# A change to a kernel

A Trainium2 kernel in raw Bass. Each change is traced through the code before it is run; then its result is given, and at the end why.

## The inputs

From the reference program:

~~~python
kernel_name = 'mk_early_fusion_d1_tok_img1024_r4_4831ce'
~~~

The reference program's inputs, by name, type and shape:

~~~text
x: float32 [16, 3, 96, 96]
txt: float32 [16, 32, 256]
L0_tok_cls_token: float32 [1, 1, 256]
L0_tok_cls_pos_embedding: float32 [1, 1, 256]
L0_tok_ln1_g: float32 [768]
L0_tok_ln1_b: float32 [768]
L0_tok_W: float32 [768, 256]
L0_tok_bias: float32 [256]
L0_tok_ln2_g: float32 [256]
L0_tok_ln2_b: float32 [256]
L0_attn_wq: float32 [256, 256]
L0_attn_wk: float32 [256, 256]
L0_attn_wv: float32 [256, 256]
L0_ffn_shared_up: float32 [1, 256, 1024]
L0_ffn_shared_down: float32 [1, 1024, 256]
L0_ffn_routed_up: float32 [8, 256, 1024]
L0_ffn_routed_down: float32 [8, 1024, 256]
L0_ffn_router_w: float32 [256, 8]
~~~

## The kernel

This version passes the check below. Parts that the changes do not touch are left out, as marked.

~~~python
from contextlib import ExitStack
import concourse.bass as bass
from concourse import mybir
F32 = mybir.dt.float32
F32R = mybir.dt.float32r
I32 = mybir.dt.int32
U32 = mybir.dt.uint32
ALU = mybir.AluOpType
ACT = mybir.ActivationFunctionType
AX = mybir.AxisListType
P = 128
NB, NPATCH, NTXT, D, F, NE = 16, 36, 32, 256, 1024, 8
SEQ = 1 + NPATCH + NTXT
T = NB * SEQ
PATCH = 768
EPS = 1e-5
KD = D // P
KF = F // P
TOK, NTOK = 96, 6
SHORT = NB * NPATCH % P
TROWS = [SHORT] + [P] * (NB * NPATCH // P)
NPT = len(TROWS)
FIRST = [sum(TROWS[:i]) for i in range(NPT)]
AROWS = [SHORT + 1] + TROWS[1:]
KP = PATCH // P
GB = 4
NG = NB // GB
GT = GB * SEQ
QSCALE = 1.0 / 16.0
NT = -(-T // P)
TPAD = NT * P
ROWS = [min(P, T - P * i) for i in range(NT)]
LAG = 3
SG = 3
NSG = NT // SG
SN = T // NSG
SROWS = [min(P, SN - P * j) for j in range(SG)]
TILES = (2 * T - 1) // P + NE
CAP = -(-T // P)
RING = 4
HB = 5
EW = 2 * KD * F
UPW = KD * F
NX = NE + 1
GROUPS_OF = [-(-min(SN * (q + 1), T) // GT) for q in range(NSG)]
FREE_ROWS = 13
EMPTY_AT = 4
S_VALID, S_RANK, S_THR, S_TILE = 0, NT, NT + NE, NT + NE + CAP
S_TOK = S_TILE + TILES
S_SPARE = S_TOK + NT
S_ONE = S_SPARE + 1
NSMALL = S_ONE + NE
def fusion_layer(nc, patches, txt, cls_token, cls_pos, ln1_gb, tok_w, tok_bias, ln2_g, ln2_b,
# ... lines 54 to 57 left out
    def sb(name, shape, dt=F32, where=ctx, side="left"):
        return where.enter_context(nc.sbuf_tensor(name, shape, dt, side=side))
    def sem(name):
        return ctx.enter_context(nc.semaphore(name))
    xn_d = nc.dram_tensor("normalized_tokens", [T + P, D], F32).ap()
    base_d = nc.dram_tensor("residual_tokens", [T, D], F32).ap()
    with ctx:
        mats = sb("mats", [P, 3, P])
        ident, upper, ones = mats[:, 0, :], mats[:, 1, :], mats[:, 2, :]
        small = sb("small", [P, NSMALL])
        warm = sb("warm", [P, 1])
        half_neg = sb("half_neg", [P, NT])
# ... lines 70 to 93 left out
        tile_from = sb("tile_from", [P, TILES])
        gate = sb("gate", [P, TILES])
        gate_parts = sb("gate_parts", [P, 2, 2 * NT], F32R)
        dest = sb("dest", [P, TILES], I32)
        turning = ExitStack()
        qk = sb("qk", [P, 2, 2, GT], where=turning)
# ... lines 100 to 120 left out
        ring0 = early.enter_context(nc.sbuf_tensor("ring0", [P, 2 * EW], F32))
# ... lines 122 to 169 left out
        shared.close()
        hgT = sb("hgT", [P, 2, 2, KF, P], F32R, side="right")
        ps = ctx.enter_context(nc.psum_tensor("ps", [P, 8, 512], F32))
        patches_in = [sem(f"patches_in{i}") for i in range(NPT)]
# ... lines 174 to 198 left out
        r_sub, r_exp, r_mask, r_prefix, r_tiles = (
            sem(n) for n in ("r_sub", "r_exp", "r_mask", "r_prefix", "r_tiles"))
        r_told, r_table_mm, r_table = sem("r_told"), sem("r_table_mm"), sem("r_table")
        xn_out = [sem(f"xn_out{i}") for i in range(2)]
        base_kept, base_in = sem("base_kept"), [sem(f"base_in{q}") for q in range(NSG)]
        trash_in = sem("trash_in")
        rows_in = [sem(f"rows_in{i}") for i in range(4)]
        p_high = sem("p_high")
        slot_free = sem("slot_free")
        empty_row = sem("empty_row")
        w_in = [sem(f"w_in{i}") for i in range(2)]
        w_free, w_ready = sem("w_free"), sem("w_ready")
        s_up, s_act, s_lo, s_down, s_base = (sem(n) for n in ("s_up", "s_act", "s_lo", "s_down", "s_base"))
# ... lines 212 to 217 left out
        def parts_of(i):
            p, parts = FIRST[i], []
            while p < FIRST[i] + TROWS[i]:
                n = min(NPATCH - p % NPATCH, FIRST[i] + TROWS[i] - p)
                parts.append((p // NPATCH, p % NPATCH, p - FIRST[i], n))
                p += n
            return parts
        def runs_of(i):
            runs = []
            for b, first, row, n in parts_of(i):
                if runs and n == NPATCH and runs[-1][4] == NPATCH:
                    runs[-1][1] += 1
                else:
                    runs.append([b, 1, first, row, n])
            return runs
        LAST_TILE = [max(i for i in range(NPT) if FIRST[i] < GB * NPATCH * (g + 1)) for g in range(NG)]
        NTURN = NG + NPT
        def turned_tile(k):
            return ps[:, k % 2, 0:KD * P].rearrange("p (c t) -> p c t", c=KD)
        def columns(n, b, images, s0, s1):
            return hT_n[:, n, :, SEQ * b:SEQ * (b + images)].rearrange("p c (b s) -> p c b s", s=SEQ)[:, :, :, s0:s1]
        def placings(k, n):
            src = turned_tile(k)
            if k < NG:
                return [(columns(n, GB * k, GB, 1 + NPATCH, SEQ), src.rearrange("p c (b s) -> p c b s", s=NTXT))]
            pairs = []
            for b, images, first, row, rows in runs_of(k - NG):
                pairs.append((columns(n, b, images, 1 + first, 1 + first + rows),
                              src[:, :, row:row + images * rows].rearrange("p c (b s) -> p c b s", s=rows)))
            if k == NG:
                pairs.append((columns(n, 0, NB, 0, 1), src[:, :, SHORT:SHORT + 1].unsqueeze(2).to_broadcast([P, KD, NB, 1])))
            return pairs
        def flat_ps(g, c):
            bank = ((2, 3), (2, 3), (4, 6), (4, 6))[g][c]
            return ps[:, bank, 0:GT]
        LANES, TABLE, TABLE_AT = 128, 256, 16
# ... lines 254 to 256 left out
        def run_steps(eng, step):
            for s in range(-1, 3):
                step(s, s % 2, first=True, x=s >= 0, tr=s >= 0)
            pairs = (TILES - 2 - 3) // 2
            with eng.Fori(0, pairs) as i:
                for c in range(2):
                    step(2 * i + (3 + c), (3 + c) % 2)
            for s in range(3 + 2 * pairs, TILES + 1):
                step(s, s % 2, x=s + 2 < TILES, up=s + 1 < TILES, tr=s < TILES)
        @block.sync
        def _(sp):
            def load_patches(i0, i1):
                for i in range(i0, i1):
                    r = TROWS[i]
                    sp.dma_start(xp[0:r, i, :], patches[FIRST[i]:FIRST[i] + r, :]).then_inc(patches_in[i], 16)
            def load_places(i):
                p, end = FIRST[i] % NPATCH, FIRST[i] % NPATCH + TROWS[i]
                row = 0
                while row < TROWS[i]:
                    n = min(TOK - p, TROWS[i] - row)
                    sp.dma_start(pe[row:row + n, i, :], c_pe[p:p + n, 0, :]).then_inc(pe_in[i], 16)
                    p, row = TOK % NPATCH, row + n
# ... lines 279 to 295 left out
            def place_images(i):
                sp.wait_ge(t_done, i + 1)
                for b, first, row, n in parts_of(i):
                    sp.dma_start(h[1 + first:1 + first + n, b, :], tt[row:row + n, i, :]).then_inc(img_in[i], 16)
            place_images(0)
            sp.dma_start(h[0:1, :, :], tt[SHORT:SHORT + 1, 0:1, :].to_broadcast([1, NB, D])).then_inc(text_in, 16)
            sp.dma_start(small[:, :], c_small).then_inc(consts_in, 16)
            sp.dma_start(rw[:, :, :], router_w.rearrange("(k p) e -> p k e", p=P)).then_inc(router_in, 16)
            for i in range(1, NPT):
# ... lines 305 to 308 left out
            def base_rows(d, q):
                whole, r = SN * q + P * (SG - 1), SROWS[SG - 1]
                return ((d[SN * q:whole, :].rearrange("(i p) d -> p i d", p=P), base[:, SG * q:SG * (q + 1) - 1, :]),
                        (d[whole:whole + r, :], base[0:r, SG * (q + 1) - 1, :]))
            def load_base(q):
                for rows, tiles in base_rows(base_d, q):
                    sp.dma_start(tiles, rows).then_inc(base_in[q], 16)
            def keep_normed(g):
                sp.wait_ge(f_normed, g + 1)
                sp.dma_start(xn_d[GT * g:GT * (g + 1), :].rearrange("(b s) d -> s b d", s=SEQ),
                             hn2[:, g % 2, :, :]).then_inc(xn_out[g % 2], 16)
            def keep_base(g):
                sp.wait_ge(f_base, g + 1)
                sp.dma_start(base_d[GT * g:GT * (g + 1), :].rearrange("(b s) d -> s b d", s=SEQ),
                             h[:, GB * g:GB * (g + 1), :]).then_inc(base_kept, 16)
# ... lines 324 to 334 left out
            def store_base(q):
                sp.wait_ge(s_base, SG * (q + 1))
                for rows, tiles in base_rows(out, q):
                    sp.dma_start(rows, tiles).then_inc(base_out, 16)
            def place_rows(t):
                sp.wait_ge(rows_in[t % 4], 16 * (t // 4 + 1))
                if t >= 2:
                    sp.wait_ge(x_tr, t - 1)
                sp.dma_start(xg[:, t % 2, :], xy_all[:, t, :]).then_inc(x_in[t % 2], 16)
# ... lines 344 to 352 left out
        def _(pool):
            link_count = [0]
            def link(ins):
                link_count[0] += 1
                ins.then_inc(s_pool, 1)
                pool.wait_ge(s_pool, link_count[0])
            def load_weights(n):
                if n < 2 * NX:
                    if n >= 2:
                        pool.wait_ge(w_free, n - 1)
                    pool.dma_start(stage[:, n % 2, :], (w_up, w_dn)[n % 2][n // 2, :, :]).then_inc(w_in[n % 2], 16)
            def tiles_before(x):
                return pool.value_load(tend_int[0:1, x - 1:x], min_val=0, max_val=TILES)
            def split(x, part, c0, c1):
                pool.wait_ge(w_in[part], 16 * (x + 1))
                hi, lo = (ring[:, x % RING, v, UPW * part + c0:UPW * part + c1] for v in range(2))
                link(nc.gpsimd.tensor_scalar(hi, stage[:, part, c0:c1], 1.0, 0.0, ALU.mult, ALU.add))
                return nc.gpsimd.tensor_tensor(lo, stage[:, part, c0:c1], hi.bitcast(F32), ALU.subtract)
            def turn_done(x):
                pool.wait_ge(w_free, 2 * x + 2)
                pool.sem_inc(w_ready, 4)
            def prepare_half(x, part, c0=0, c1=UPW):
                if x > RING and part == 0 and c0 == 0:
                    pool.wait_ge(ffn_done, tiles_before(x - RING) + 1)
                    pool.sem_inc(slot_free, 1)
                elif x in (RING - 1, RING) and part == 0:
                    pool.wait_ge(ffn_done, 1)
                last = split(x, part, c0, c1)
                if c1 < UPW:
                    return
                last.then_inc(w_free, 1)
                if part == 1:
                    turn_done(x)
                load_weights(2 * x + part + 2)
            link(nc.gpsimd.memset(half_neg[:, :], -0.5))
            pool.sem_inc(half_ready, 1)
# ... lines 389 to 392 left out
            def root(o, i, n, done):
                nc.gpsimd.tensor_tensor(o, i, half_neg[0:n, 0:o.shape[-1]], ALU.pow).then_inc(done, 1)
            def make_counters():
                pool.wait_ge(first_in, 32)
                link(nc.gpsimd.memset(same_expert[:, :], 1.0))
                nc.gpsimd.memset(same_expert[:, :].rearrange("p (e n) -> p e n", e=NE)[:, :, 0:1], 0.0)
                nc.gpsimd.memset(told[:, :, :, TILES:].bitcast(F32), 0.0)
                nc.gpsimd.tensor_scalar(counters[:, :, :], mats[:, 1:3, :], 1.0, 0.0, ALU.mult, ALU.add).then_inc(r_counters, 1)
            def attention_root(i):
                pool.wait_ge(a_stats, i + 1)
                r = AROWS[i]
                root(ars[0:r, i:i + 1], amv[0:r, i, 1:2], r, a_rstd)
            def text_root():
                pool.wait_ge(x_stats, 1)
                root(xrs[:, :], xmv[:, :, 1], P, x_rstd)
            def place_rows_of(i):
                pool.wait_ge(pe_in[i], 16 * (1 if i == 0 else 2))
                r = TROWS[i]
                nc.gpsimd.tensor_tensor(pe[0:r, i, :], pe[0:r, i, :], vecs[0:r, 1, :], ALU.add).then_inc(pe_ready, 1)
            def attention_weights():
                pool.wait_ge(attn_w_in, 48)
                nc.gpsimd.tensor_scalar(wqk2[:, 0, :, :, :].rearrange("p w k d -> p (w k d)"),
                                        wqk[:, :, :, :].rearrange("p w k d -> p (w k d)"), 1.0, 0.0, ALU.mult, ALU.add)
                nc.gpsimd.tensor_scalar(wv2[:, 0, :, :].rearrange("p k d -> p (k d)"),
                                        wvs[:, :, :].rearrange("p k d -> p (k d)"), 1.0, 0.0, ALU.mult, ALU.add).then_inc(a_whi, 1)
            def tok_root(i):
                pool.wait_ge(t_stats, i + 1)
                r = TROWS[i]
                root(trs[0:r, i:i + 1], tmv[0:r, i, 1:2], r, t_rstd)
            def tok_root2(i):
                pool.wait_ge(t_stats2, i + 1)
                r, n = TROWS[i], NPT + i
                root(trs[0:r, n:n + 1], tmv[0:r, n, 1:2], r, t_rstd2)
            def flat_root(g):
                pool.wait_ge(f_stats, g + 1)
                root(rs2[:, g, :], mv2[:, g, :, 1], SEQ, f_rstd)
            PIECE = UPW // 4
            def piece(x, n):
                part, k = n // 4, n % 4
                last = split(x, part, PIECE * k, PIECE * (k + 1))
                if k == 3:
                    last.then_inc(w_free, 1)
                    if part == 1:
                        turn_done(x)
                    load_weights(2 * x + part + 2)
            pool.wait_ge(ones_ready, 1)
            tok_root(0)
# ... lines 440 to 491 left out
            def gather_rows(t0, t1):
                for t in range(t0, t1):
                    if t >= 4:
                        pool.wait_ge(rows_in[t % 4], 16 * (t // 4))
                    pool.indirect_dma_start(
                        xy_all[:, t, :], None, xn_d,
                        bass.IndirectOffsetOnAxis(ap=dest[:, t:t + 1].bitcast(U32), axis=0)).then_inc(rows_in[t % 4], 16)
            def add_rows(t0, t1):
                for t in range(t0, t1):
                    if t >= 1:
                        pool.wait_ge(y_out, pool.value_load(additions[0:1, t:t + 1], min_val=16, max_val=16 * TILES))
                        pool.sem_inc(rows_free, 1)
                    pool.wait_ge(y_ready, t + 1)
                    pool.indirect_dma_start(out, bass.IndirectOffsetOnAxis(ap=dest[:, t:t + 1].bitcast(U32), axis=0),
                                            xy_all[:, t, :], None, compute_op=ALU.add).then_inc(y_out, 16)
            pool.wait_ge(r_table, 1)
            pool.wait_ge(trash_in, 32)
            for n in range(2):
# ... lines 510 to 517 left out
            prepare_half(3, 1)
            pool.wait_ge(base_out, 16 * 2 * NSG)
            pool.wait_ge(r_additions, 1)
            gather_rows(13, 15)
# ... lines 522 to 549 left out
        def _(act):
# ... lines 551 to 554 left out
            def tok_norm(i):
                act.wait_ge(t_shift, i + 1)
                r = TROWS[i]
                nc.scalar.activation(xp[0:r, i, :], xp[0:r, i, :], ACT.Identity, bias=tnb[0:r, i:i + 1],
                                     scale=trs[0:r, i:i + 1]).then_inc(t_normed, 1)
            def tok_turned(i):
                act.wait_ge(t_tr, i + 1)
                if i >= 2:
                    act.wait_ge(t_mm, i - 1)
                r = TROWS[i]
                for c in range(KP if i else KP // 2):
                    last = nc.scalar.activation(xT[:, i % 2, c, 0:r],
                                                ps[:, 2 + 4 * (i % 2) + c // 3, P * (c % 3):P * (c % 3) + r],
                                                ACT.Identity, bias=lngb[:, 1, c:c + 1], scale=lngb[:, 0, c:c + 1])
                last.then_inc(t_aff, 1)
            def attention_norm(i):
                act.wait_ge(a_norm_in, i + 1)
                r = AROWS[i]
                nc.scalar.activation(tn[0:r, i, :], tt[0:r, i, :], ACT.Identity, bias=anb[0:r, i:i + 1],
                                     scale=ars[0:r, i:i + 1]).then_inc(a_normed, 1)
            def text_norm(j0, j1):
                act.wait_ge(x_shift, 1)
                for j in range(j0, j1):
                    nc.scalar.activation(xtxt[:, j, :], xtxt[:, j, :], ACT.Identity, bias=xnb[:, j:j + 1],
                                         scale=xrs[:, j:j + 1]).then_inc(x_normed, 1)
            def attention_copy(k):
                act.wait_ge(a_tr, k + 1)
                for o, i in placings(k, 0):
                    last = nc.scalar.activation(o, i, ACT.Copy)
                last.then_inc(a_hT, 1)
            def attention_values(g):
                act.wait_ge(a_v, g + 1)
                if g >= 2:
                    act.wait_ge(a_pv, g - 1)
                nc.scalar.activation(vv[:, g % 2, :, :].rearrange("p (a b) d -> p a (b d)", a=2),
                                     ps[0:SEQ, 6:8, :], ACT.Copy).then_inc(a_vs, 1)
            def attention_exp(g):
                act.wait_ge(a_sub, g + 1)
                if g >= 1:
                    act.wait_ge(a_pT, g)
                for b in range(GB):
                    last = nc.scalar.activation(pr[:, b, :], ps[0:SEQ, 7, SEQ * b:SEQ * (b + 1)], ACT.Exp,
                                                bias=asm[:, 0, b:b + 1], scale=QSCALE, accum_out=asm[:, 1, b:b + 1])
                last.then_inc(a_exp, 1)
            def attention_probs(g):
                act.wait_ge(a_pT, g + 1)
                if g >= 1:
                    act.wait_ge(a_pv, g)
                nc.scalar.activation(prT[:, :, :], ps[0:SEQ, 6, 0:GT].rearrange("p (b s) -> p b s", b=GB),
                                     ACT.Copy).then_inc(a_pTs, 1)
            def flat_norm(g):
                act.wait_ge(f_shift, g + 1)
                if g >= 2:
                    act.wait_ge(f_tr, g - 1)
                    act.wait_ge(xn_out[g % 2], 16)
                for b in range(GB):
                    last = nc.scalar.activation(hn2[:, g % 2, b, :], h[:, GB * g + b, :], ACT.Identity,
                                                bias=nb2[:, g, b:b + 1], scale=rs2[:, g, b:b + 1])
                last.then_inc(f_normed, 1)
            def flat_base(g):
                for b in range(GB):
                    last = nc.scalar.activation(h[:, GB * g + b, :], h[:, GB * g + b, :], ACT.Identity,
                                                bias=nb2[:, g, b:b + 1], scale=sp2[:, g, b:b + 1])
                last.then_inc(f_base, 1)
            def flat_high(g):
                act.wait_ge(f_tr, g + 1)
                for c in range(KD):
                    nc.scalar.activation(hT_n[:, 0, c, GT * g:GT * (g + 1)], flat_ps(g, c), ACT.Copy).then_inc(f_hi, 1)
            tok_norm(0)
            act.wait_ge(first_in, 32)
            tok_norm(1)
            tok_turned(0)
            tok_turned(1)
            tok_norm(2)
            text_norm(0, 2)
            tok_norm(3)
            tok_turned(2)
            attention_copy(0)
            attention_copy(1)
            text_norm(2, 4)
            tok_norm(4)
            attention_norm(0)
            attention_copy(2)
            tok_turned(3)
            attention_copy(3)
            tok_turned(4)
            attention_norm(1)
            attention_copy(4)
            attention_norm(2)
            attention_copy(5)
            attention_norm(3)
            attention_copy(6)
            attention_copy(7)
            attention_norm(4)
            attention_values(0)
            attention_copy(8)
            for g in range(NG - 1):
                attention_exp(g)
                attention_probs(g)
                if g >= 1:
                    flat_norm(g - 1)
                attention_values(g + 1)
                if g >= 1:
                    flat_high(g - 1)
                    flat_base(g - 1)
            attention_exp(NG - 1)
            def shared_act(n0, n1):
                for n in range(n0, n1):
                    act.wait_ge(s_up, n + 1)
                    up = ps[:, up_bank[n % 2], 0:SN]
                    if n >= HB:
                        act.wait_ge(s_down, n - HB + 1)
                    nc.scalar.activation(hid[:, n % HB, 0, :], up, ACT.Gelu)
                    nc.scalar.activation(up, up, ACT.Gelu).then_inc(s_act, 1)
            def expert_high(n):
                part, k = n // 4, n % 4
                if k == 0:
                    act.wait_ge(w_in[part], 16 * 3)
                if n == 0:
                    act.wait_ge(base_kept, 16 * NG)
                c = slice(UPW * part + 512 * k, UPW * part + 512 * (k + 1))
                nc.scalar.activation(ring[:, 2, 0, c], stage[:, part, 512 * k:512 * (k + 1)], ACT.Copy).then_inc(p_high, 1)
            for i in range(NPT):
                act.wait_ge(img_in[i], 16 * len(parts_of(i)))
            shared_act(0, 2)
            flat_norm(2)
            shared_act(2, 3)
            flat_high(2)
            shared_act(3, 4)
            flat_norm(3)
            shared_act(4, 5)
            flat_high(3)
            shared_act(5, 6)
            flat_base(2)
            shared_act(6, 7)
            act.wait_ge(r_sub, 1)
            nc.scalar.activation(rout[:, 1, :], rout[:, 0, :], ACT.Exp).then_inc(r_exp, 1)
            shared_act(7, 8)
            flat_base(3)
            shared_act(8, 11)
            for n in range(8):
                shared_act(11 + n, 12 + n)
                expert_high(n)
            shared_act(19, NSG * KF)
            def x_high(s, c, first=False):
                act.wait_ge(x_tr, s + 3)
                if not (first and s < 0):
                    act.wait_ge(e_up, 2 * s + 2)
                nc.scalar.activation(xgT[:, c, 0, :, :], ps[:, 4, 0:KD * P].rearrange("p (k t) -> p k t", k=KD),
                                     ACT.Copy).then_inc(x_hi, 1)
            for s in (-2, -1):
                x_high(s, s % 2, first=True)
            def step(s, c, first=False, x=True, up=True, tr=True):
                if x:
                    x_high(s, c, first)
                if up:
                    if not (first and s < 1):
                        act.wait_ge(e_tr, 2 * s)
                    for half in range(2):
                        act.wait_ge(e_up, 2 * s + (3 + half))
                        nc.scalar.activation(hg[:, 1 - c, 512 * half:512 * (half + 1)], ps[:, hidden_bank + half, :],
                                             ACT.Gelu).then_inc(e_act, 1)
                if tr:
                    if not (first and s < 2):
                        act.wait_ge(ffn_done, s)
                    for half in range(2):
                        act.wait_ge(e_tr, 2 * s + (1 + half))
                        nc.scalar.activation(hgT[:, c, 0, 4 * half:4 * half + 4, :],
                                             ps[:, turned_bank + half, :].rearrange("p (k t) -> p k t", k=4),
                                             ACT.Copy).then_inc(e_hi, 1)
            run_steps(act, step)
        @block.tensor
        def _(te):
            def transpose(o, i, n):
                return nc.tensor.transpose(o, i, ident[0:n, 0:n])
            def ring_place(turn):
                return nc.s_assert_within(turn % 4, 0, RING - 1,
                                          skip_runtime_bounds_check_because="eplace is made of a place in the ring")
            def tok_transposes(i):
                te.wait_ge(t_normed, i + 1)
                if i >= 2:
                    te.wait_ge(t_aff, i - 1)
                if i == 2:
                    te.wait_ge(t_aff_half, 1)
                r = TROWS[i]
                for c in range(KP):
                    last = transpose(ps[:, 2 + 4 * (i % 2) + c // 3, P * (c % 3):P * (c % 3) + r],
                                     xp[0:r, i, P * c:P * (c + 1)], r)
                last.then_inc(t_tr, 1)
            def tok_product(i):
                if i >= 2:
                    te.wait_ge(t_gain, i - 1)
                r = TROWS[i]
                o = ps[0:r, 4 + i % 2, 0:D]
# ... lines 749 to 800 left out
            def attention_scores(g):
                te.wait_ge(a_rope, g + 1)
                te.wait_ge(a_vs, g + 1)
                for b in range(GB):
                    for c in range(KD):
                        last = nc.tensor.matmul(ps[0:SEQ, 7, SEQ * b:SEQ * (b + 1)], qk[:, c, 0, SEQ * b:SEQ * (b + 1)],
                                                qk[:, c, 1, SEQ * b:SEQ * (b + 1)], start=c == 0, stop=c == KD - 1)
                last.then_inc(a_scores, 1)
            def attention_probs(g):
                te.wait_ge(a_exp, g + 1)
                for b in range(GB):
                    last = transpose(ps[0:SEQ, 6, SEQ * b:SEQ * (b + 1)], pr[:, b, :], SEQ)
                last.then_inc(a_pT, 1)
            def attention_out(g):
                te.wait_ge(a_pTs, g + 1)
                te.wait_ge(a_low, NTURN)
                if g >= 2:
                    te.wait_ge(a_h2, g)
                for b in range(GB):
                    last = nc.tensor.matmul(ps[0:SEQ, b // 2, D * (b % 2):D * (b % 2 + 1)], prT[:, b, :],
                                            vv[:, g % 2, b, :], start=True, stop=True)
                last.then_inc(a_pv, 1)
# ... lines 823 to 835 left out
            def x_transposes(s, c, first=False):
                te.wait_ge(x_in[c], 8 * s + (32 - 8 * c))
                if not (first and s < -1):
                    te.wait_ge(x_lo, s + 2)
                for k in range(KD):
                    last = transpose(ps[:, 4, P * k:P * (k + 1)], xg[:, c, P * k:P * (k + 1)], P)
                last.then_inc(x_tr, 1)
            def split_product(o, pairs):
                for n, (a, b) in enumerate(pairs):
                    nc.tensor.matmul(o, a[0], b[0], start=n == 0, stop=False)
                    nc.tensor.matmul(o, a[0], b[1], start=False, stop=False)
                    last = nc.tensor.matmul(o, a[1], b[0], start=False, stop=n == len(pairs) - 1)
                return last
            def logits_of(i):
                return ps[:, 7, 2 * NE * i:2 * NE * (i + 1)]
# ... lines 851 to 862 left out
            def shared_up(n0, n1):
                for n in range(n0, n1):
                    q, f = n // KF, n % KF
                    te.wait_ge(f_lo, GROUPS_OF[q])
                    if n >= 2:
                        te.wait_ge(s_lo, n - 1)
                    split_product(ps[:, up_bank[n % 2], 0:SN],
                                  [([ring[:, 0, v, F * c + P * f:F * c + P * (f + 1)] for v in range(2)],
                                    [hT_n[:, v, c, SN * q:SN * (q + 1)] for v in range(2)]) for c in range(KD)]
                                  ).then_inc(s_up, 1)
            def shared_down(n0, n1):
                for n in range(n0, n1):
                    q, f = n // KF, n % KF
                    te.wait_ge(s_lo, n + 1)
                    if n == 0:
                        te.wait_ge(a_h2, NG)
                    for j in range(SG):
# ... lines 880 to 883 left out
                        for m, (x, y) in enumerate(((0, 0), (0, 1), (1, 0))):
                            last = nc.tensor.matmul(ps[0:SROWS[j], down_bank[j], 0:D], a[x], b[y], start=f == 0 and m == 0,
                                                    stop=f == KF - 1 and m == 2)
                    last.then_inc(s_down, 1)
            def shared_steps(n0, n1):
                for n in range(n0, n1):
                    shared_up(n, n + 1)
                    shared_down(n - LAG, n - LAG + 1)
# ... lines 892 to 949 left out
            for n in range(2 * NT):
                r = ROWS[n % NT]
                last = nc.tensor.matmul(ps[:, 6, TABLE:TABLE + 3 * (TILES + 1)].rearrange("p (a t) -> p a t", a=3), in_lane[0:r, n, :],
                                        told[0:r, :, n, :], start=n == 0, stop=n == 2 * NT - 1)
            last.then_inc(r_table_mm, 1)
            shared_steps(TABLE_AT, NSG * KF)
            te.wait_ge(r_tiles, 1)
            first_turn = te.value_load(eplace[0:1, 0:1], min_val=4, max_val=4 * NX + RING)
            for n in range(NSG * KF - LAG, NSG * KF):
                shared_down(n, n + 1)
                if n + 1 < NSG * KF:
                    x_transposes(n + 1 - NSG * KF, (n + 1 - NSG * KF) % 2, first=True)
            te.wait_ge(s_down, NSG * KF)
            te.sem_inc(ffn_done, 1)
            def step(s, c, first=False, x=True, up=True, tr=True):
# ... lines 965 to 993 left out
                if not (first and s < 1):
# ... lines 995 to 1000 left out
                    split_product(ps[:, 5, 0:D],
                                  [([hgT[:, 1 - c, v, k, :] for v in range(2)],
                                    [w[:, v, UPW + D * k:UPW + D * (k + 1)] for v in range(2)])
                                   for k in range(KF)]).then_inc(ffn_done, 1)
            run_steps(te, step)
        @block.vector
        def _(dve):
            v = nc.vector
            link_count = [0]
            def link(ins):
                link_count[0] += 1
                ins.then_inc(s_dve, 1)
                dve.wait_ge(s_dve, link_count[0])
            def tok_stats(i):
                dve.wait_ge(patches_in[i], 16)
                r = TROWS[i]
                for j in range(2):
                    last = v.bn_stats(tst[0:r, i, 6 * j:6 * j + 6], xp[0:r, i, 384 * j:384 * (j + 1)])
                link(last)
                link(v.bn_aggr(tmv[0:r, i, :], tst[0:r, i, :]))
                v.tensor_scalar(tmv[0:r, i, 1:2], tmv[0:r, i, 1:2], EPS, None, ALU.add).then_inc(t_stats, 1)
            def tok_turned(i):
                dve.wait_ge(first_in, 32)
                dve.wait_ge(t_tr, i + 1)
                r = TROWS[i]
                for c in range(KP // 2, KP):
                    last = v.tensor_scalar(xT[:, i % 2, c, 0:r], ps[:, 2 + 4 * (i % 2) + c // 3, P * (c % 3):P * (c % 3) + r],
                                           lngb[:, 0, c:c + 1], lngb[:, 1, c:c + 1], ALU.mult, ALU.add)
                last.then_inc(t_aff_half, 1)
            def tok_shift(i):
                dve.wait_ge(t_rstd, i + 1)
                r = TROWS[i]
                v.scalar_tensor_tensor(out=tnb[0:r, i:i + 1], in0=tmv[0:r, i, 0:1], scalar=-1.0, in1=trs[0:r, i:i + 1],
                                       op0=ALU.mult, op1=ALU.mult).then_inc(t_shift, 1)
            def tok_stats2(i):
                dve.wait_ge(t_mm, i + 1)
                if i == 0:
                    dve.wait_ge(tok_vec_in, 32)
                r, n = TROWS[i], NPT + i
                o = ps[0:r, 4 + i % 2, 0:D]
                link(v.bn_stats(tst[0:r, n, 0:6], o))
                link(v.bn_aggr(tmv[0:r, n, :], tst[0:r, n, 0:6]))
                v.tensor_scalar(tmv[0:r, n, 1:2], tmv[0:r, n, 1:2], EPS, None, ALU.add).then_inc(t_stats2, 1)
                v.scalar_tensor_tensor(out=tt[0:r, i, :], in0=o, scalar=tmv[0:r, n, 0:1], in1=vecs[0:r, 0, :],
                                       op0=ALU.subtract, op1=ALU.mult).then_inc(t_gain, 1)
            def tok_end(i):
                dve.wait_ge(t_rstd2, i + 1)
                dve.wait_ge(t_gain, i + 1)
                dve.wait_ge(pe_ready, i + 1)
                if i == 0:
                    dve.wait_ge(cls_in, 32)
                r, n = AROWS[i], NPT + i
                v.scalar_tensor_tensor(out=tt[0:r, i, :], in0=tt[0:r, i, :], scalar=trs[0:r, n:n + 1], in1=pe[0:r, i, :],
                                       op0=ALU.mult, op1=ALU.add).then_inc(t_done, 1)
            cos, sin = (rope[:, n:n + 1, :].unsqueeze(1).to_broadcast([P, 4, GB, SEQ]) for n in range(2))
            def attention_front(i):
                dve.wait_ge(t_done, i + 1)
                r = AROWS[i]
                link(v.bn_stats(ast[0:r, i, :], tt[0:r, i, :]))
                link(v.bn_aggr(amv[0:r, i, :], ast[0:r, i, :]))
                v.tensor_scalar(amv[0:r, i, 1:2], amv[0:r, i, 1:2], EPS, None, ALU.add).then_inc(a_stats, 1)
            def attention_bias(i):
                dve.wait_ge(a_rstd, i + 1)
                r = AROWS[i]
                v.scalar_tensor_tensor(out=anb[0:r, i:i + 1], in0=amv[0:r, i, 0:1], scalar=-1.0, in1=ars[0:r, i:i + 1],
                                       op0=ALU.mult, op1=ALU.mult).then_inc(a_norm_in, 1)
            def text_stats():
                dve.wait_ge(rows_of_text_in, 16)
                for j in range(NG):
                    last = v.bn_stats(xst[:, j, :], xtxt[:, j, :])
                link(last)
                for j in range(NG):
                    last = v.bn_aggr(xmv[:, j, :], xst[:, j, :])
                link(last)
                v.tensor_scalar(xmv[:, :, 1], xmv[:, :, 1], EPS, None, ALU.add).then_inc(x_stats, 1)
            def text_shift():
                dve.wait_ge(x_rstd, 1)
                v.scalar_tensor_tensor(out=xnb[:, :], in0=xmv[:, :, 0], scalar=-1.0, in1=xrs[:, :], op0=ALU.mult,
                                       op1=ALU.mult).then_inc(x_shift, 1)
            def attention_low(k):
                dve.wait_ge(a_hT, k + 1)
                for (o, i), (high, _) in zip(placings(k, 1), placings(k, 0)):
                    last = v.tensor_tensor(o, i, high.bitcast(F32), ALU.subtract)
                last.then_inc(a_low, 1)
            def attention_weights(n):
                dve.wait_ge(a_whi, 1)
                if n < 2:
                    v.tensor_tensor(wqk2[:, 1, n, :, :], wqk[:, n, :, :], wqk2[:, 0, n, :, :].bitcast(F32),
                                    ALU.subtract).then_inc(a_w, 1)
                else:
                    v.tensor_tensor(wv2[:, 1, :, :], wvs[:, :, :], wv2[:, 0, :, :].bitcast(F32), ALU.subtract).then_inc(a_w, 1)
            def attention_turn(g):
                if g == 0:
                    dve.wait_ge(rope_in, 16)
                else:
                    dve.wait_ge(a_scores, g)
                dve.wait_ge(a_qk, g + 1)
                halves = ps[:, 2:6, 0:GT].rearrange("p w (b s) -> p w b s", b=GB)
                link(v.tensor_tensor(qk[:, :, :, :].rearrange("p n w (b s) -> p (n w) b s", b=GB), halves, cos, ALU.mult))
                link(v.tensor_tensor(halves, halves, sin, ALU.mult))
            def attention_rope(g):
                v.tensor_tensor(qk[:, 0, :, :], qk[:, 0, :, :], ps[:, 4:6, 0:GT], ALU.add)
                v.tensor_tensor(qk[:, 1, :, :], qk[:, 1, :, :], ps[:, 2:4, 0:GT], ALU.subtract).then_inc(a_rope, 1)
            def attention_softmax(g):
                dve.wait_ge(a_scores, g + 1)
                s3 = ps[0:SEQ, 7, 0:GT].rearrange("p (b s) -> p b s", b=GB)
                link(v.tensor_reduce(asm[:, 0, :], s3, AX.X, ALU.max))
                v.tensor_scalar(asm[:, 0, :], asm[:, 0, :], -QSCALE, None, ALU.mult).then_inc(a_sub, 1)
            def attention_sums(g):
                dve.wait_ge(a_exp, g + 1)
                link(v.reciprocal(asm[:, 2, :], asm[:, 1, :]))
            def attention_probs(g):
                dve.wait_ge(a_pT, g + 1)
                dve.wait_ge(a_pv, g)
                v.tensor_copy(prT[:, :, :], ps[0:SEQ, 6, 0:GT].rearrange("p (b s) -> p b s", b=GB)).then_inc(a_pTs, 1)
            def attention_end(g):
                dve.wait_ge(a_pv, g + 1)
                if g == 0:
                    dve.wait_ge(text_in, 32)
                for i in range(LAST_TILE[g - 1] + 1 if g else 0, LAST_TILE[g] + 1):
                    dve.wait_ge(img_in[i], 16 * len(parts_of(i)))
                for b in range(GB):
                    last = v.scalar_tensor_tensor(
                        out=h[:, GB * g + b, :], in0=ps[0:SEQ, b // 2, D * (b % 2):D * (b % 2 + 1)],
                        scalar=asm[:, 2, b:b + 1], in1=h[:, GB * g + b, :], op0=ALU.mult, op1=ALU.add)
                last.then_inc(a_h2, 1)
            def flat_stats(g):
                dve.wait_ge(a_h2, g + 1)
                for b in range(GB):
                    last = v.bn_stats(st2[:, g, b, :], h[:, GB * g + b, :])
                link(last)
                for b in range(GB):
                    last = v.bn_aggr(mv2[:, g, b, :], st2[:, g, b, :])
                link(last)
                v.tensor_scalar(mv2[:, g, :, 1], mv2[:, g, :, 1], EPS, None, ALU.add).then_inc(f_stats, 1)
            def flat_shift(g):
                dve.wait_ge(f_rstd, g + 1)
                v.tensor_scalar(sp2[:, g, :], rs2[:, g, :], 1.0, None, ALU.add)
                v.scalar_tensor_tensor(out=nb2[:, g, :], in0=mv2[:, g, :, 0], scalar=-1.0, in1=rs2[:, g, :],
                                       op0=ALU.mult, op1=ALU.mult).then_inc(f_shift, 1)
            def flat_low(g):
                cols = slice(GT * g, GT * (g + 1))
                for c in range(KD):
                    dve.wait_ge(f_hi, KD * g + c + 1)
                    last = v.tensor_tensor(hT_n[:, 1, c, cols], flat_ps(g, c), hT_n[:, 0, c, cols].bitcast(F32), ALU.subtract)
                last.then_inc(f_lo, 1)
# ... lines 1147 to 1194 left out
            v.memset(zero[:, :], 0.0).then_inc(empty_row, 1)
            v.tensor_scalar(tile_from[:, :], small[:, S_TILE:S_TILE + TILES], float(P), None, ALU.mult)
            v.tensor_scalar(token[:, :], small[:, S_TOK:S_TOK + NT], -float(T + P), None, ALU.add)
            dve.wait_ge(router_in, 16)
            link(v.tensor_copy(rws[:, :, 0, :], rw[:, :, :]))
            v.tensor_tensor(rws[:, :, 1, :], rw[:, :, :], rws[:, :, 0, :].bitcast(F32), ALU.subtract).then_inc(rws_ready, 1)
            def shared_parts(n0, n1):
                for n in range(n0, n1):
                    dve.wait_ge(s_act, n + 1)
                    v.tensor_tensor(hid[:, n % HB, 1, :], ps[:, up_bank[n % 2], 0:SN], hid[:, n % HB, 0, :].bitcast(F32),
                                    ALU.subtract).then_inc(s_lo, 1)
            def shared_end(i0, i1):
                for i in range(i0, i1):
                    dve.wait_ge(s_down, KF * (i // SG + 1))
                    dve.wait_ge(base_in[i // SG], 16 * 2)
                    r = SROWS[i % SG]
                    v.tensor_tensor(base[0:r, i, :], base[0:r, i, :], ps[0:r, down_bank[i % SG], 0:D], ALU.add).then_inc(s_base, 1)
# ... lines 1212 to 1237 left out
            over_e = lambda a: a.unsqueeze(2).to_broadcast([P, NT, NE])
            rank = small[:, S_RANK:S_RANK + NE].unsqueeze(1).to_broadcast([P, NT, NE])
            dve.wait_ge(logits, 1)
            lg = ps[:, 7, 0:2 * NT * NE].rearrange("p (n v e) -> p n v e", v=2, e=NE)
# ... lines 1242 to 1264 left out
            v.memset(shifted[:, 0:1, :].bitcast(F32), 0.0)
            v.tensor_tensor(shifted[:, 1:, :], n3(rout[:, 4, :]), over_e(small[:, S_VALID:S_VALID + NT]), ALU.mult).then_inc(r_mask, 1)
            dve.wait_ge(r_counters, 1)
            dve.wait_ge(r_mask, 1)
# ... lines 1269 to 1275 left out
            link(v.tensor_copy(rtab[:, 0, :], ps[:, 6, NE * NT:NE * (NT + 1)]))
            v.tensor_scalar(lanes[:, :], ps[:, 6, LANES:LANES + P], -float(P), None, ALU.add)
            c3 = rcmp[:, :].rearrange("p (e k) -> p e k", k=CAP)
            link(v.tensor_tensor(c3, rtab[:, 0, :].unsqueeze(2).to_broadcast([P, NE, CAP]),
                                 small[:, S_THR:S_THR + CAP].unsqueeze(1).to_broadcast([P, NE, CAP]), ALU.is_gt))
            link(v.tensor_reduce(rtab[:, 1, :], c3, AX.X, ALU.add))
            link(v.tensor_tensor_scan(rtab[:, 2, :], small[:, S_ONE:S_ONE + NE], rtab[:, 1, :], 0.0, ALU.mult, ALU.add))
            link(v.tensor_scalar(unused[:, :], rtab[:, 2, NE - 1:NE], -1.0, float(TILES), ALU.mult, ALU.add))
            link(v.tensor_scalar(rtab[:, 2, EMPTY_AT:], rtab[:, 2, EMPTY_AT:], unused[:, :], None, ALU.add))
            link(v.tensor_tensor(rtab[:, 3, :], rtab[:, 2, :], rtab[:, 1, :], ALU.subtract))
            link(v.tensor_scalar(rtab[:, 3, :], rtab[:, 3, :], float(P), None, ALU.mult))
            shared_parts(10, 11)
            shared_end(0, SG)
            link(v.tensor_tensor(n3(rout[:, 5, :]), n3(ps[:, 6, 0:NE * NT]),
                                 rtab[:, 3, :].unsqueeze(1).to_broadcast([P, NT, NE]), ALU.add))
            for k in range(2):
                link(v.tensor_tensor(rout[:, 6 + k, :], rout[:, 5, :], rpick[:, k, :], ALU.mult))
                last = v.tensor_reduce(slot[:, NT * k:NT * (k + 1)], n3(rout[:, 6 + k, :]), AX.X, ALU.add)
            link(last)
            shared_parts(11, 12)
            link(v.tensor_copy(tend_int[:, :], rtab[0:1, 2, :]))
            TO = 2 * NT
            link(v.tensor_tensor(above, slot[:, :].unsqueeze(2).to_broadcast([P, TO, TILES]),
                                 tile_from[:, :].unsqueeze(1).to_broadcast([P, TO, TILES]), ALU.is_ge))
            link(v.tensor_reduce(turn_count[:, :], above.bitcast(F32), AX.X, ALU.add))
            link(v.scalar_tensor_tensor(out=lane[:, :], in0=turn_count[:, :], scalar=-float(P), in1=slot[:, :],
                                        op0=ALU.mult, op1=ALU.add))
            shared_parts(12, 13)
            v.tensor_copy(in_tile[:, :, TILES - 1:], above[:, :, TILES - 1:].bitcast(F32))
            v.tensor_tensor(in_tile[:, :, 0:TILES - 1], above[:, :, 0:TILES - 1].bitcast(F32), above[:, :, 1:TILES].bitcast(F32),
                            ALU.subtract)
            link(v.tensor_tensor(mark[:, :].rearrange("p (k n) -> p k n", k=2),
                                 token[:, :].unsqueeze(1).to_broadcast([P, 2, NT]),
                                 lane[:, :].rearrange("p (k n) -> p k n", k=2), ALU.subtract))
            over_tiles = lambda a: a.unsqueeze(2).to_broadcast([P, TO, TILES])
            v.tensor_tensor(told[:, 0, :, 0:TILES], in_tile[:, :, :], over_tiles(mark[:, :]), ALU.mult)
            for part in range(2):
                v.tensor_tensor(told[:, 1 + part, :, 0:TILES], in_tile[:, :, :], over_tiles(gates[:, part, :].bitcast(F32)), ALU.mult)
            shared_parts(13, 14)
            v.tensor_tensor(in_lane[:, :, :], lanes[:, :].unsqueeze(1).to_broadcast([P, TO, P]),
                            lane[:, :].unsqueeze(2).to_broadcast([P, TO, P]), ALU.is_equal).then_inc(r_told, 1)
            shared_parts(14, TABLE_AT)
            e3 = ecmp[:, :].rearrange("p (t e) -> p t e", e=NE)
            link(v.tensor_tensor(e3, small[:, S_TILE:S_TILE + TILES].unsqueeze(2).to_broadcast([P, TILES, NE]),
                                 rtab[:, 2, :].unsqueeze(1).to_broadcast([P, TILES, NE]), ALU.is_ge))
            link(v.tensor_reduce(etab[:, :], e3, AX.X, ALU.add))
            link(v.tensor_scalar(etab[:, :], etab[:, :], float(NE - 1), None, ALU.min))
            link(v.tensor_scalar(ekeep[:, 0, :], etab[0:1, :], float(RING - 1), float(-RING), ALU.is_ge, ALU.mult))
            link(v.tensor_scalar(ekeep[:, 1, :], etab[0:1, :], float(2 * RING - 1), float(-RING), ALU.is_ge, ALU.mult))
            link(v.tensor_tensor(ekeep[:, 0, :], ekeep[:, 0, :], ekeep[:, 1, :], ALU.add))
            link(v.tensor_scalar(ekeep[:, 1, :], etab[0:1, :], 5.0, 5.0, ALU.mult, ALU.add))
            v.tensor_tensor(eplace[:, :], ekeep[:, 0, :], ekeep[:, 1, :], ALU.add).then_inc(r_tiles, 1)
            tile_no = small[0:1, S_TILE:S_TILE + TILES]
            link(v.tensor_tensor(e3[0:1], e3[0:1], rtab[0:1, 2, :].unsqueeze(1).to_broadcast([1, TILES, NE]), ALU.mult))
            link(v.tensor_reduce(ytab[:, 0, :], e3[0:1], AX.X, ALU.max))
            first = rtab[0:1, 2, EMPTY_AT - 1:EMPTY_AT]
            link(v.tensor_tensor(unused[0:1, :], unused[0:1, :], first, ALU.add))
            link(v.tensor_scalar(ytab[:, 1, :], tile_no, unused[0:1, :], None, ALU.min))
            link(v.scalar_tensor_tensor(out=ytab[:, 1, :], in0=tile_no, scalar=first, in1=ytab[:, 1, :],
                                        op0=ALU.is_ge, op1=ALU.mult))
            link(v.tensor_tensor(ytab[:, 0, :], ytab[:, 0, :], ytab[:, 1, :], ALU.max))
            v.tensor_scalar(additions[:, :], ytab[:, 0, :], 1.0, 16.0, ALU.max, ALU.mult).then_inc(r_additions, 1)
            dve.wait_ge(r_table_mm, 1)
            v.tensor_scalar(dest[:, :], ps[:, 6, TABLE:TABLE + TILES], small[:, S_SPARE:S_SPARE + 1], None,
                            ALU.add).then_inc(r_table, 1)
            table = ps[:, 6, TABLE:TABLE + 3 * (TILES + 1)].rearrange("p (a t) -> p a t", a=3)
            link(v.tensor_copy(gate[:, :], table[:, 1, 0:TILES]))
            v.tensor_tensor(gate[:, :], gate[:, :], table[:, 2, 0:TILES], ALU.add)
            def expert_low(n):
                part, k = n // 4, n % 4
                dve.wait_ge(p_high, n + 1)
                c = slice(UPW * part + 512 * k, UPW * part + 512 * (k + 1))
                last = v.tensor_tensor(ring[:, 2, 1, c], stage[:, part, 512 * k:512 * (k + 1)],
                                       ring[:, 2, 0, c].bitcast(F32), ALU.subtract)
                if k == 3:
                    last.then_inc(w_free, 1)
            shared_parts(TABLE_AT, TABLE_AT + 1)
            for n in range(8):
                expert_low(n)
                if n < 2:
                    shared_parts(TABLE_AT + 1 + n, TABLE_AT + 2 + n)
                elif n == 2:
                    shared_end(SG, 2 * SG)
                else:
                    shared_parts(TABLE_AT + n, TABLE_AT + 1 + n)
            def x_low(s, c, first=False):
                dve.wait_ge(x_hi, s + 3)
                v.tensor_tensor(xgT[:, c, 1, :, :], ps[:, 4, 0:KD * P].rearrange("p (k t) -> p k t", k=KD),
                                xgT[:, c, 0, :, :].bitcast(F32), ALU.subtract).then_inc(x_lo, 1)
            for s in (-2, -1):
                x_low(s, s % 2, first=True)
            shared_end(2 * SG, NT)
            def step(s, c, first=False, x=True, up=True, tr=True):
                if x:
                    x_low(s, c, first)
                if tr:
                    for half in range(2):
                        dve.wait_ge(e_hi, 2 * s + (1 + half))
                        v.tensor_tensor(hgT[:, c, 1, 4 * half:4 * half + 4, :],
                                        ps[:, turned_bank + half, :].rearrange("p (k t) -> p k t", k=4),
                                        hgT[:, c, 0, 4 * half:4 * half + 4, :].bitcast(F32),
                                        ALU.subtract).then_inc(e_lo, 1)
                if not (first and s < 1):
                    dve.wait_ge(ffn_done, s + 1)
                    v.tensor_scalar(xy_all[:, bass.ds(s - 1, 1), :].rearrange("p a d -> p (a d)"), ps[:, 5, 0:D],
                                    gate[:, bass.ds(s - 1, 1)], None, ALU.mult).then_inc(y_ready, 1)
            run_steps(dve, step)
def kernel(**inputs):
    import numpy as np
    import concourse.bacc as bacc
    from concourse.bass_utils import run_bass_kernel_spmd
    a = {k.removeprefix("L0_"): np.asarray(v) for k, v in inputs.items()}
    f32 = np.float32
    side, ps = 6, 16
    patches = a["x"].reshape(NB, 3, side, ps, side, ps).transpose(0, 2, 4, 3, 5, 1).reshape(NB * NPATCH, PATCH)
    halves = np.concatenate([np.arange(0, D, 2), np.arange(1, D, 2)])
    up = np.concatenate([a["ffn_shared_up"], a["ffn_routed_up"]])
    down = np.concatenate([a["ffn_shared_down"], a["ffn_routed_down"]])
    k = np.arange(P)
    mats = np.stack([np.eye(P), k[:, None] < k[None, :], np.ones((P, P))], 1).astype(f32)
    tok = P * np.arange(NT + 1)[None, :] + k[:, None]
    tok[:, NT] = T + k
    row = lambda x: np.broadcast_to(np.asarray(x)[None, :], (P, len(x)))
    small = np.concatenate([tok[:, :NT] < T, row(NE - np.arange(NE)), row(np.r_[-1, P * np.arange(1, CAP)]), row(np.arange(TILES)),
                            tok, row(np.ones(NE))], 1).astype(f32)
    omega = (1.0 / f32(10000.0) ** (np.arange(D // 4, dtype=f32) / f32(D // 4 - 1))).astype(f32)
    yy, xx = np.meshgrid(np.arange(side), np.arange(side), indexing="ij")
    ya, xa = (v.reshape(-1)[:, None].astype(f32) * omega[None, :] for v in (yy, xx))
    pe = np.concatenate([np.sin(xa), np.cos(xa), np.sin(ya), np.cos(ya)], 1).astype(f32)
    pe = pe[np.arange(NB * NPATCH) % NPATCH].reshape(NTOK, TOK, D).transpose(1, 0, 2)
    theta = np.power(f32(10000.0), (f32(-2.0) * (np.arange(D // 2, dtype=f32) - f32(1.0)) / f32(D)).astype(f32)).astype(f32)
    angle = theta[:, None] * np.arange(SEQ, dtype=f32)[None, :]
    rope = np.stack([np.cos(angle), np.sin(angle)], 1).astype(f32)
    arrays = {
# ... lines 1410 to 1413 left out
        "w_up": up.reshape(NX, KD, P, F).transpose(0, 2, 1, 3).reshape(NX, P, UPW),
        "w_dn": down.reshape(NX, KF, P, D).transpose(0, 2, 1, 3).reshape(NX, P, UPW),
        "router_w": a["ffn_router_w"], "c_mats": mats, "c_small": small, "c_pe": pe, "c_rope": rope,
    }
    nc = bacc.Bacc("TRN2", target_bir_lowering=False, num_devices=1)
    data, args = {}, {}
    for name, v in arrays.items():
        data[f"in_{name}"] = np.ascontiguousarray(v)
        args[name] = nc.dram_tensor(f"in_{name}", v.shape, F32, kind="ExternalInput").ap()
    args["out"] = nc.dram_tensor("out_tokens", (T + P, D), F32, kind="ExternalOutput").ap()
# ... lines 1424 to 1427 left out
~~~

## The check

Each version is built for the chip and then run in the instruction-level simulator with its race detector on. The run must end, and the outputs must be finite and agree with the reference within bounds. A version can fail by a data race, a semaphore race, a deadlock, NaN or inf, wrong values, a read of memory that it has not written, or a refusal by the build. The simulator fills memory that was never written with NaN and refuses most reads of bytes that still belong to an earlier tile. The race detector takes semaphore waits and drains, with what follows from them, as order. Queue order serves between TensorE's matmuls and transposes, except in the row-tile case below; on another engine it does not order a compute instruction's write after an earlier compute instruction's read, whatever the distance. It also counts as data races, when nothing orders them, two engines on one PSUM bank and 32-partition quadrant, reads included; two matmuls from different row tiles of one tiling mode into one bank and quadrant; and two Pool instructions in which different Q7 cores both read or both write the same 16 partitions, the cores being counted from each operand's start partition. A wait on an engine's compute instruction covers its earlier compute instructions. Most reads of SBUF or PSUM bytes last written under another tensor's name are refused, padding included.

## Change 1, to the kernel above

~~~diff
--- before.py
+++ after.py
@@ -691,11 +691,11 @@
             nc.scalar.activation(rout[:, 1, :], rout[:, 0, :], ACT.Exp).then_inc(r_exp, 1)
             shared_act(7, 8)
             flat_base(3)
-            shared_act(8, 11)
+            shared_act(8, 14)
             for n in range(8):
-                shared_act(11 + n, 12 + n)
+                shared_act(14 + n, 15 + n)
                 expert_high(n)
-            shared_act(19, NSG * KF)
+            shared_act(22, NSG * KF)
             def x_high(s, c, first=False):
                 act.wait_ge(x_tr, s + 3)
                 if not (first and s < 0):
@@ -1325,6 +1325,12 @@
             link(v.tensor_tensor(ekeep[:, 0, :], ekeep[:, 0, :], ekeep[:, 1, :], ALU.add))
             link(v.tensor_scalar(ekeep[:, 1, :], etab[0:1, :], 5.0, 5.0, ALU.mult, ALU.add))
             v.tensor_tensor(eplace[:, :], ekeep[:, 0, :], ekeep[:, 1, :], ALU.add).then_inc(r_tiles, 1)
+            dve.wait_ge(r_table_mm, 1)
+            v.tensor_scalar(dest[:, :], ps[:, 6, TABLE:TABLE + TILES], small[:, S_SPARE:S_SPARE + 1], None,
+                            ALU.add).then_inc(r_table, 1)
+            table = ps[:, 6, TABLE:TABLE + 3 * (TILES + 1)].rearrange("p (a t) -> p a t", a=3)
+            link(v.tensor_copy(gate[:, :], table[:, 1, 0:TILES]))
+            v.tensor_tensor(gate[:, :], gate[:, :], table[:, 2, 0:TILES], ALU.add)
             tile_no = small[0:1, S_TILE:S_TILE + TILES]
             link(v.tensor_tensor(e3[0:1], e3[0:1], rtab[0:1, 2, :].unsqueeze(1).to_broadcast([1, TILES, NE]), ALU.mult))
             link(v.tensor_reduce(ytab[:, 0, :], e3[0:1], AX.X, ALU.max))
@@ -1335,12 +1341,6 @@
                                         op0=ALU.is_ge, op1=ALU.mult))
             link(v.tensor_tensor(ytab[:, 0, :], ytab[:, 0, :], ytab[:, 1, :], ALU.max))
             v.tensor_scalar(additions[:, :], ytab[:, 0, :], 1.0, 16.0, ALU.max, ALU.mult).then_inc(r_additions, 1)
-            dve.wait_ge(r_table_mm, 1)
-            v.tensor_scalar(dest[:, :], ps[:, 6, TABLE:TABLE + TILES], small[:, S_SPARE:S_SPARE + 1], None,
-                            ALU.add).then_inc(r_table, 1)
-            table = ps[:, 6, TABLE:TABLE + 3 * (TILES + 1)].rearrange("p (a t) -> p a t", a=3)
-            link(v.tensor_copy(gate[:, :], table[:, 1, 0:TILES]))
-            v.tensor_tensor(gate[:, :], gate[:, :], table[:, 2, 0:TILES], ALU.add)
             def expert_low(n):
                 part, k = n // 4, n % 4
                 dve.wait_ge(p_high, n + 1)
~~~

### Trace

1. Hunks in order.
   - ScalarE: `shared_act(8, 11)` becomes `(8, 14)`, the interleaved call becomes `shared_act(14 + n, 15 + n)`, and the tail becomes `shared_act(22, NSG * KF)`. This touches `hid`, the up banks, `ring[:, 2, 0]`, `stage`, `s_act` and `p_high`.
   - VectorE: the wait on `r_table_mm`, the `dest` write with `r_table`, and the two `gate` instructions appear after `eplace`. They touch PSUM bank 6.
   - VectorE: the same block is removed from after `additions`.

2. Coverage of indices. T = 1104, NT = 9, NSG = 3, KF = 8, so there are 24 shared steps. ScalarE now runs 8..13, 14..21 and 22..23. Before, it ran 8..10, 11..18 and 19..23. Each n appears once and in order, so `s_act` still counts correctly.

3. Can `shared_act(8, 14)` run without the expert pieces? Act 13 needs `s_up` 14 and `s_down` 9. `shared_up(13)` needs `s_lo` 12, which VectorE reaches at `shared_parts(11, 12)`. That call precedes every `p_high` wait. TensorE issues `shared_down(8)` after `shared_up(11)`. No expert piece is needed here.

4. Do `expert_low` and the later ScalarE steps form a cycle? `expert_high(n)` follows act 14+n, which needs `s_up` 15+n (hence `s_lo` 13+n) and `s_down` 10+n.
   - n = 0: VectorE has finished part 16, so `s_lo` is 17 against 13 needed.
   - n = 3: parts through 18 give 19 against 16.
   - n = 7: parts through 22 give 23 against 20.

   For the downs, TensorE interleaves `shared_down(n - LAG)`. Before `shared_up(14+n)` it has issued down 10+n, so `s_down` can reach 11+n. That also suffices.

5. Reuse of the down banks may carry a wait on `s_base` (in the left-out part of `shared_down`). The first down of q = 2 is 16, issued before `shared_up(20)`, which feeds `expert_high(6)`. `shared_end(SG, 2 * SG)` runs after `expert_low(2)`, which needs only act 16 and down 12. That `shared_end` needs `s_down` 16, meaning down 15 after `shared_up(18)`, which wants `s_lo` 17; it stands at 19. Even with such a wait, the order advances.

6. Last trips. At n = 5, `shared_parts(21, 22)` wants act 21, which follows `expert_high(6)`. At n = 6, part 22 wants act 22, which follows `expert_high(7)` and act 21. Act 21 needs `s_lo` 20, and VectorE has 22. Part 23 wants act 23, for which `shared_up(23)` needs `s_lo` 22. All are reachable.

7. The moved wait on `r_table_mm`: can TensorE get there? The table matmuls precede `shared_steps(TABLE_AT, ...)` and depend on `r_told`, already incremented before `shared_parts(14, TABLE_AT)`. That call also needed acts 14 and 15, with `expert_high(0)` between them. Its waits are `w_in[0]` 48 and `base_kept` 64, and neither is fed by the moved VectorE block. The third part-0 load, `load_weights(4)`, needs `w_free` 3 from the first halves. The wait closes.

8. Moved data. `dest` and `gate` read bank 6 behind `r_table_mm`. `small` is long loaded. The linked copy completes before the `gate` addition reads it. The next instruction writes `e3`, whose previous reader was linked, and uses no `gate` or `dest` bytes. `ytab` and `unused` keep their links, and `additions` still signals `r_additions`. Later links also wait past the last `gate` write before the step reads it. The bank-6 reads still precede the same later `s_lo` increments, so later bank reuse has no less order.

9. Does publishing `r_table` before `r_additions` expose anything? Pool waits `r_additions` separately before using the printed later work, and gathers need `dest` and the `r_table`, `trash_in` waits, not `additions`. Lines after it are partly left out, but `additions` is loaded in `add_rows`.

10. Was a transitive order lost? `s_act` 13 and 14 formerly implied `base_kept`; they no longer do. If `told` or `in_lane` overlay `h`, that would matter, but their allocation is left out. `r_table` still follows `s_act` 16, so it follows `expert_high(0)` and its `base_kept` wait. Gathers into `xy_all` therefore keep that order.

11. Ring and stage. `expert_high` still holds its `w_in` and `base_kept` waits. `expert_low(3)` and `expert_low(7)` free the halves through `w_free` after both engines have read them, since each waits `p_high`. Nothing overwrites a stage half earlier.

12. Weighing: no printed line yields a cycle or an unordered access. The riskiest new access is the earlier bank-6 read into `dest`, closed by `dve.wait_ge(r_table_mm, 1)`. The remaining risk is a hidden overlay that relied on the earlier `base_kept` wait. The forecast is a pass.

Verdict before the run: it passes the check (chance of passing: 80 in 100).

### Result

The version failed with a semaphore race.

~~~text
SemaphoreRace: DVE (I-4585) increments semaphore 204:w_free from 4 to 5 and is not ordered after Pool (I-369)'s wait for it >= 4, which can be met by Pool (I-367) (incremented it to 4) and also by this update: on hardware the wait may pass after either.
~~~

## Trying a fix

The message says that DVE raises `w_free` from 4 to 5 without being ordered after Pool's wait for 4. The raise to 5 is in `expert_low(3)`. The count of 4 ends x = 1, and `load_weights(5)` waits for 4 before it issues the third `w_in[1]` load. `expert_high(4)` waits for `w_in[1]` at 48. It used to precede act 16, which `shared_parts(16, 17)` awaits, so DVE inherited Pool's wait. Now `expert_high(4)` follows act 18. Before its fifth release DVE has awaited acts up to 18 and four `p_high`, which carry `w_in[0]` alone. `shared_act(14 + n, 15 + n)` set this off. A repair must put Pool's wait before the release. A direct DVE wait keeps the new schedule; waiting in `expert_high(0)` would hold ScalarE earlier than before. `expert_low(7)` already follows `expert_high(4)`.

~~~diff
--- before.py
+++ after.py
@@ -1345,4 +1345,6 @@
                 part, k = n // 4, n % 4
                 dve.wait_ge(p_high, n + 1)
+                if n == 3:
+                    dve.wait_ge(w_in[1], 16 * 3)
                 c = slice(UPW * part + 512 * k, UPW * part + 512 * (k + 1))
                 last = v.tensor_tensor(ring[:, 2, 1, c], stage[:, part, 512 * k:512 * (k + 1)],
~~~

The third `w_in[1]` load is issued after Pool's wait for `w_free` 4, so the DVE release to 5 now follows it. The fourth such load needs `w_free` 6, which DVE raises after the new wait, so `w_in[1]` gains no race. Load 5 needs no release from `expert_low`, and the old ScalarE order awaited it before act 16, so a deadlock is unlikely. The lost `base_kept` order before `in_lane` remains a smaller risk. Chance of passing: 86 in 100.

The patched version passed the check.

The run confirms that a VectorE wait on `w_in[1]` closes the race, and no second fault showed; the patched version was not run on a chip. It is a cure and leaves both parts of the change in place. It gives up some overlap: the whole fourth `expert_low` piece waits for load 5, though only its increment needs the order. The same wait before `expert_high(3)` on ScalarE would also serve. The try's "must" is too strict: a release ordered after Pool's own increment to 4 would meet the rule too. The "fifth release" is the one that raises `w_free` to 5, the first by VectorE, and the four `p_high` also carry `base_kept`.

## Why change 1 failed

The rule that decides the case comes from the message and the check: an increment that could also meet a wait must be ordered after that wait, or after the increments that the wait counted. Pool waits for 4 twice, in `turn_done(1)` and in `load_weights(5)`.

Before the change, `shared_parts(TABLE_AT, TABLE_AT + 1)` protected these lines through `s_act` 17. On a chip, an increment arriving before Pool's own could release `w_ready` and the stage reload early; that timing was not run.

The trace in hindsight. Step 11 went wrong in its last sentence: "Nothing overwrites a stage half earlier." Its account of the readers holds, but it did not ask who else waits on `w_free`: the release to 5 can meet Pool's wait for 4, behind which load 5 overwrites the second half. Step 12's "no printed line yields a cycle or an unordered access" falls with it. The waits in `turn_done` and `load_weights` are printed.

Step 10 asked the right question, yet followed only `base_kept`. Listing which `expert_high` each `s_act` value used to imply would have shown what `s_act` 17 lost. It also omits `s_act` 15 from the values that lost `base_kept`.

Step 4's supplied counts are false. Parts 16, 18 and 22 wait for acts issued after `expert_high(0)`, `expert_high(3)` and `expert_high(7)`, so 17, 19 and 23 are not available there. The needed 13, 16 and 20 come from parts 12, 15 and 19, so no deadlock follows. The 22 that step 6 offers for act 21 is circular in the same way, since part 21 waits for act 21; part 19 supplies the 20 it needs.

Step 5 understates what `expert_low(2)` needs. Its own wait, `p_high` 3, needs act 16 and `s_down` 12, which is down 11. On VectorE's queue it also follows `shared_parts(18, 19)`, which waits for act 18, issued after `expert_high(3)`. Act 18 needs `s_lo` 17 and `s_down` 14, both reachable by then, so the step's conclusion stands.

To carry over. When work on one queue is reinterleaved, list for each signal value every wait it formerly implied. Check whether another engine's increment of a shared counter, here `w_free`, relied on one of them to stay behind an earlier wait, or behind the increments which that wait counts.
